# A change to a kernel

A Trainium2 kernel in Tile for eight cores. Each change is traced through the code before it is run; then its result is given, and at the end why.

## The inputs

From the reference program:

~~~python
kernel_name = 'mk_seq_preln_d2_jaxref_r8_7c849b'
~~~

The reference program's inputs, by name, type and shape, before any split over the cores:

~~~text
L0_attn_x: bfloat16 [2, 1024, 512]
L0_attn_Wq: bfloat16 [512, 512]
L0_attn_Wk: bfloat16 [512, 128]
L0_attn_Wv: bfloat16 [512, 128]
L0_attn_Wo: bfloat16 [512, 512]
L0_ffn_kernel: bfloat16 [512, 512]
L0_ffn_bias: bfloat16 [512]
L1_attn_qkv_w: bfloat16 [12288, 512]
L1_attn_out_w: bfloat16 [512, 4096]
L1_attn_gate_w: bfloat16 [4096, 512]
L1_attn_norm_w: bfloat16 [4096]
L1_ffn_W: bfloat16 [512, 512]
L1_ffn_b: bfloat16 [512]
L1_ffn_A: bfloat16 [64, 512]
L1_ffn_B: bfloat16 [512, 64]
L1_ffn_gate_w: bfloat16 [4, 512]
L1_ffn_gate_b: bfloat16 [4]
~~~

## The kernel

This version passes the check below. Parts that the changes do not touch are left out, as marked.

~~~python
import numpy as np
import ml_dtypes
# ... lines 3 to 8 stand in the diff
AX = mybir.AxisListType
G8 = [list(range(8))]
ALLC = ("core_a", "core_b", "hbm")
def input_shard_spec():
    return {
        "L0_attn_Wq": (None, ALLC),
        "L0_attn_Wk": (None, ALLC),
        "L0_attn_Wv": (None, ALLC),
        "L1_attn_qkv_w": (ALLC, None),
        "L1_attn_gate_w": (ALLC, None),
        "L1_attn_out_w": (None, ALLC),
        "L1_attn_norm_w": (ALLC,),
# ... lines 21 to 23 left out
def _tables():
# ... lines 25 to 28 left out
    rope = np.stack(
        [np.concatenate([cos16, sin16], 0), np.concatenate([cos16, cos16], 0), np.concatenate([sin16, sin16], 0)], 1
    )
    rope = np.tile(rope, (4, 1, 1))
# ... lines 33 to 44 left out
    tri = (diff >= 0).astype(np.float64)
    return (
# ... lines 47 to 49 left out
        _bf(np.concatenate([np.eye(128), tri], 1)),
    )
def kernel(tc, ins, outs):
    nc = tc.nc
    out = outs[0]
    rope_np, dec_np, sm_np, id_np = _tables()
    rope_d = nc.inline_tensor(rope_np, name="rope_tab")
    dec_d = nc.inline_tensor(dec_np, name="decay_tab")
    sm_d = nc.inline_tensor(sm_np, name="decay_small")
    id_d = nc.inline_tensor(id_np, name="ident_tri")
    x_d = ins["L0_attn_x"]
    pid = nc.sync.partition_id()
    import contextlib
# ... lines 63 to 69 stand in the diff
        def mm(shape=(128, 512), dt=F32, tag="mm"):
            return ps.tile(list(shape), dt, name=tag, tag=tag, bufs=PSB[tag])
        def r4(shape, name):
            return rp.tile(list(shape), BF, name=name, tag="r4")
        def load(name, shape, src, eng=nc.sync, dt=BF):
            t = cst.tile(shape, dt, name=name)
            eng.dma_start(out=t[:], in_=src)
            return t
        es.enter_context(
            tc.manual_schedule(
                engines={
                    mybir.EngineType.PE,
                    mybir.EngineType.Activation,
                    mybir.EngineType.DVE,
                    mybir.EngineType.Pool,
                    mybir.EngineType.SP,
                }
# ... lines 87 to 128 stand in the diff
        dsm = cst.tile([128, 8], F32, name="dsm")
# ... lines 130 to 138 stand in the diff
        nc.sync.dma_start(out=ag_n[0:64, :], in_=ins["L1_ffn_A"][:, :])
        nc.sync.dma_start(out=ag_n[64:68, :], in_=ins["L1_ffn_gate_w"][:, :])
        lb_n = load("lb_n", [128, 4, 64], ins["L1_ffn_B"].rearrange("(o p) r -> p o r", p=128))
        bias1 = load("bias1", [1, 512], ins["L1_ffn_b"].rearrange("(o n) -> o n", o=1))
        gb = load("gb", [1, 4], ins["L1_ffn_gate_b"].rearrange("(o n) -> o n", o=1))
# ... lines 144 to 222 stand in the diff
                    nc.tensor.matmul(
                        pvv[:, b, :], lhsT=xT[:, k, 128 * b : 128 * b + 128], rhs=wv[:, k, :], start=(k == 0), stop=(k == 3)
                    )
# ... lines 226 to 235 stand in the diff
                    for j in range(4):
                        nc.tensor.matmul(
                            po[:, q, j, :],
                            lhsT=pt[:, j, 128 * q : 128 * q + 128],
                            rhs=VA[bt, hk][:, ck, 0:17],
                            start=(c == 0 and q == 0 and j == 0),
                            stop=(c == nch - 1 and q == 3 and j == 3),
                            skip_group_check=True,
                        )
            prev = None
            for c in range(nch):
                hk, ck = divmod(c, 4)
                off = max(0, 128 * c - 512 * h)
                pt = r4([128, 4, 512], "a_pt")
                for j in range(4):
                    sp = mm(tag="s")
                    nc.tensor.matmul(
                        sp[:, off:512],
                        lhsT=KT[bt, hk][32 * j : 32 * j + 32, 128 * ck : 128 * ck + 128],
                        rhs=qt[32 * j : 32 * j + 32, off:512],
                        start=True,
                        stop=True,
                        tile_position=(32 * j, 0),
                    )
                    nc.scalar.activation(pt[:, j, off:512], sp[:, off:512], ACT.Exp, scale=0.25)
                    if j == 3 and hk == h:
                        nc.gpsimd.tensor_tensor(
                            out=pt[:, :, off : off + 128],
                            in0=pt[:, :, off : off + 128],
                            in1=tri.unsqueeze(1).to_broadcast([128, 4, 128]),
                            op=ALU.mult,
# ... lines 267 to 272 stand in the diff
            yield
            rc = wk2.tile([128, 4, 4], F32, name="a_rc")
            nc.vector.reciprocal(out=rc[:], in_=po[:, :, :, 16])
            ao = wk2.tile([128, 4, 4, 16], BF, name="a_ao", bufs=1)
# ... lines 277 to 282 stand in the diff
                    rec[:],
                    ao[:].rearrange("p b j d -> p b (j d)"),
                    remote_sem=cc.sems[0],
                    rearrange="R (S a) b c -> S (b a) R c",
                )
                cc.wait_inc(cc.sems[0], inc, acquire=[rec[:]])
            REC[bt, h] = rec
            yield
        x2t = {bt: cst.tile([128, 512], F32, name=f"x2_{bt}") for bt in range(2)}
        lb = cst.tile([64, 512], BF, name="lb")
        def norm_bf(src, sl, name, res, eps=1e-5):
            st = wk2.tile([128, 6], F32, name=name + "_st")
            mv = wk2.tile([128, 2], F32, name=name + "_mv")
            nc.vector.bn_stats(out=st[sl, :], in_=src)
            nc.vector.bn_aggr(out=mv[sl, :], in_=st[sl, :])
            r = rstd_of(mv[sl, 1:2], eps, sl, 1)
            yield
            y = wk2.tile([128, 512], BF, name=name + "_y", bufs=1)
            nc.vector.tensor_scalar(
                out=y[sl, :], in0=src, scalar1=mv[sl, 0:1], scalar2=r[sl, 0:1], op0=ALU.subtract, op1=ALU.mult
            )
            res.append(y)
        def stage_b(bt, h):
            rec = REC[bt, h]
            sl = slice(64 * h, 64 * h + 64)
            pt = mm((128, 4, 64), BF)
# ... lines 309 to 320 left out
            def tr(y, name):
                pt = mm((128, 4, 64), BF)
                for k in range(4):
                    nc.tensor.transpose(pt[:, k, :], y[sl, 128 * k : 128 * k + 128], ident[sl, sl])
                yT = wk2.tile([128, 4, 64], BF, name=name, bufs=1)
                nc.vector.tensor_copy(out=yT[:], in_=pt[:])
                return yT
            res = []
# ... lines 329 to 333 left out
            nc.tensor.matmul(p2[sl, :], lhsT=ones[0:1, 0:64], rhs=bias0[0:1, :], start=True, stop=False)
            for k in range(4):
                nc.tensor.matmul(p2[sl, :], lhsT=y1T[:, k, :], rhs=wf[:, k, :], start=False, stop=(k == 3))
            x2 = x2t[bt]
            nc.vector.tensor_tensor(out=x2[sl, :], in0=p2[sl, :], in1=x1[sl, :], op=ALU.add)
            yield from norm_bf(x2[sl, :], sl, "b2", res)
            yield
            hS = tr(res[1], "b_hS")
            hT = r4([128, 8, 4, 4, 16], "b_hR")
            hv = hT[:].rearrange("p r k b a -> p r (k b a)")
            with tc.collective(replica_groups=G8, shared_outs=[hv], sems=1) as cc:
                inc = cc.remote_dma_broadcast_einops(
                    hv, hS[:].rearrange("p k t -> p (k t)"), remote_sem=cc.sems[0], repeat="R p f -> S p R f"
                )
                cc.wait_inc(cc.sems[0], inc, acquire=[hv])
# ... lines 349 to 369 stand in the diff
        def prep_out():
            owT_l = r4([128, 4, 512], "wtmp")
            nws = cst.tile([128, 4], F32, name="nws")
            nc.vector.tensor_scalar(out=nws[:], in0=nw[:], scalar1=0.5, scalar2=None, op0=ALU.mult)
            for j in range(4):
                pt = mm((128, 4, 128), BF)
                for o in range(4):
                    nc.tensor.transpose(pt[:, o, :], ow_n[:, o, 128 * j : 128 * j + 128], ident)
                nc.vector.tensor_scalar(
                    out=owT_l[:, j, :],
                    in0=pt[:].rearrange("p o c -> p (o c)"),
                    scalar1=nws[:, j : j + 1],
                    scalar2=None,
# ... lines 383 to 395 stand in the diff
                for k in range(4):
                    nc.tensor.transpose(pt[:, k, :], w1_n[:, o, 128 * k : 128 * k + 128], ident)
                nc.vector.tensor_copy(out=w1T[:, :, 128 * o : 128 * o + 128], in_=pt[:])
                yield
            pt = mm((128, 4, 68), BF)
            for k in range(4):
                nc.tensor.transpose(pt[:, k, :], ag_n[:, 128 * k : 128 * k + 128], ident[0:68, 0:68])
            nc.vector.tensor_copy(out=agT[:], in_=pt[:])
            yield
            pt = mm((64, 4, 128), BF)
            for o in range(4):
                nc.tensor.transpose(pt[:, o, :], lb_n[:, o, :], ident)
            nc.vector.tensor_copy(out=lb[:], in_=pt[:].rearrange("p o c -> p (o c)"))
            yield
        gbuf = {bt: cst.tile([128, 2, 8, 256], BF, name=f"gbuf{bt}") for bt in range(2)}
        ssr = {bt: cst.tile([128, 8], F32, name=f"ssr{bt}") for bt in range(2)}
        kvst, GS, SSS = {}, {}, {}
        def chunk(n, tanh_silu):
            bt, h, c = n // 8, (n // 4) % 2, n % 4
            hC = HC[bt, h][:, c].rearrange("p k r a -> p k (r a)")
            T = {}
# ... lines 417 to 431 stand in the diff
                if name == "vn":
                    for k in range(4):
                        nc.tensor.matmul(
                            sp[:], lhsT=hC[:, k], rhs=wT[:, k, 2].rearrange("p j d -> p (j d)"), start=(k == 0), stop=(k == 3)
                        )
                else:
                    w = {"qT": wT[:, :, 0], "kT": wT[:, :, 1], "tg": gT[:]}[name]
                    for j in range(4):
                        for k in range(4):
                            nc.tensor.matmul(
                                sp[:, 128 * j : 128 * j + 128], lhsT=w[:, k, j, :], rhs=hC[:, k], start=(k == 0), stop=(k == 3)
                            )
                act(name, sp)
            first = h == 0 and c == 0
            last = h == 1 and c == 3
            def chain():
# ... lines 448 to 462 left out
                if not last:
                    pt = mm((128, 4, 128), BF, tag="ch")
# ... lines 465 to 472 left out
                po = mm((128, 4, 128), tag="ch")
# ... lines 474 to 504 left out
                if c == 3:
                    gb_ = gbuf[bt][:, h]
                    sr = ssr[bt][64 * h : 64 * h + 64, :].unsqueeze(2)
                    with tc.collective(replica_groups=G8, shared_outs=[gb_, sr], sems=1) as cc:
                        i1 = cc.remote_dma_broadcast_einops(
                            sr, sss[:], remote_sem=cc.sems[0], rearrange="R (S a) b c -> S (b a) R c"
                        )
                        i2 = cc.remote_dma_broadcast_einops(
                            gb_,
                            gs[:].rearrange("p s j b a -> p s (j b a)"),
                            remote_sem=cc.sems[0],
                            rearrange="R p S f -> S p R f",
                        )
# ... lines 518 to 600 stand in the diff
            for _ in range(n):
                if next(g, "end") == "end":
                    return False
            return True
# ... lines 605 to 648 stand in the diff
            for i, name in enumerate(("vn", "kT", "qT", "tg")):
                if n < 16:
                    unit(name)
# ... lines 652 to 664 stand in the diff
~~~

## The check

Each version is built for the chip and then run in the instruction-level simulator with its race detector on. The run must end, and the outputs must be finite and agree with the reference within bounds. A version can fail by a data race, a semaphore race, a deadlock, NaN or inf, wrong values, a read of memory that it has not written, or a refusal by the build. The simulator fills memory that was never written with NaN and refuses most reads of bytes that still belong to an earlier tile. Tile gives a tile its slot at its first write; tiles of one tag take their slots in the order in which the code first writes them, while other ready work may be reordered; a deadlock over slots is found when the kernel is built.

## Change 1, to the kernel above

~~~diff
--- before.py
+++ after.py
@@ -3,6 +3,8 @@
 from concourse import mybir
 import concourse.bass as bass
 F32 = mybir.dt.float32
+I32 = mybir.dt.int32
+ET = mybir.EngineType
 BF = mybir.dt.bfloat16
 ACT = mybir.ActivationFunctionType
 ALU = mybir.AluOpType
@@ -63,7 +65,7 @@
     with contextlib.ExitStack() as es:
         cst = es.enter_context(tc.sbuf_pool(name="cst", bufs=1))
         wk2 = es.enter_context(tc.sbuf_pool(name="wk2", bufs=2))
-        rp = es.enter_context(tc.sbuf_pool(name="rp", bufs=14))
+        rp = es.enter_context(tc.sbuf_pool(name="rp", bufs=13))
         wk3 = es.enter_context(tc.sbuf_pool(name="wk3", bufs=4))
         ps = es.enter_context(tc.psum_pool(name="ps", bufs=1))
         PSB = {"s": 2, "acc": 1, "qk": 2, "ch": 2, "mm": 1}
@@ -87,42 +89,49 @@
             )
         )
         xt = {}
-        def load_x(bt, h):
+        def load_x(bt, h, parts=1):
             t = r4([128, 4, 512], "x_in")
-            nc.sync.dma_start(out=t[:], in_=x_d[bt, 512 * h : 512 * h + 512, :].rearrange("(b p) d -> p b d", p=128))
+            w = 4 // parts
+            for i in range(parts):
+                lo = 512 * h + 128 * w * i
+                nc.sync.dma_start(
+                    out=t[:, w * i : w * i + w, :], in_=x_d[bt, lo : lo + 128 * w, :].rearrange("(b p) d -> p b d", p=128)
+                )
             xt[bt, h] = t
-        load_x(0, 0)
-        wq = load("wq", [128, 4, 64], ins["L0_attn_Wq"].rearrange("(k p) n -> p k n", p=128), nc.scalar)
-        wk = load("wk", [128, 4, 16], ins["L0_attn_Wk"].rearrange("(k p) n -> p k n", p=128), nc.scalar)
-        wv = load("wv", [128, 4, 16], ins["L0_attn_Wv"].rearrange("(k p) n -> p k n", p=128), nc.scalar)
-        idt = load("idt", [128, 256], id_d[:, :])
-        ident, tri = idt[:, 0:128], idt[:, 128:256]
-        rope = cst.tile([128, 2, 3, 512], BF, name="rope")
-        nc.sync.dma_start(out=rope[:, 0], in_=rope_d[:, :, 0:512])
-        load_x(0, 1)
-        nc.sync.dma_start(out=rope[:, 1], in_=rope_d[:, :, 512:1024])
-        wo = load("wo", [128, 4, 512], ins["L0_attn_Wo"].rearrange("(k p) n -> p k n", p=128))
-        xres = {bt: cst.tile([128, 512], BF, name=f"xres{bt}") for bt in range(2)}
-        def load_xres(bt):
-            for h in range(2):
-                for b in range(4):
-                    p = 64 * h + 16 * b
-                    v = x_d[bt, 512 * h + 128 * b : 512 * h + 128 * b + 128, :].rearrange("(s a) d -> s a d", s=8)
-                    nc.sync.dma_start(
-                        out=xres[bt][p : p + 16, :], in_=v[bass.ds(pid, 1), :, :].rearrange("s a d -> (s a) d")
-                    )
-        load_xres(0)
-        wf = load("wf", [128, 4, 512], ins["L0_ffn_kernel"].rearrange("(k p) n -> p k n", p=128))
-        bias0 = load("bias0", [1, 512], ins["L0_ffn_bias"].rearrange("(o n) -> o n", o=1))
         wn = []
-        for j in range(4):
+        def load_wn(j):
             t = r4([128, 4, 512], "wtmp")
             nc.sync.dma_start(
                 out=t[:, 0:3, :], in_=ins["L1_attn_qkv_w"][384 * j : 384 * j + 384, :].rearrange("(c p) d -> p c d", p=128)
             )
             nc.sync.dma_start(out=t[:, 3, :], in_=ins["L1_attn_gate_w"][128 * j : 128 * j + 128, :])
             wn.append(t)
+        load_x(0, 0, 4)
+        wq = load("wq", [128, 4, 64], ins["L0_attn_Wq"].rearrange("(k p) n -> p k n", p=128), nc.scalar)
+        wk = load("wk", [128, 4, 16], ins["L0_attn_Wk"].rearrange("(k p) n -> p k n", p=128), nc.scalar)
+        wv = load("wv", [128, 4, 16], ins["L0_attn_Wv"].rearrange("(k p) n -> p k n", p=128), nc.scalar)
+        idt = load("idt", [128, 256], id_d[:, :])
+        ident, tri = idt[:, 0:128], idt[:, 128:256]
+        load_wn(0)
+        rope = cst.tile([128, 2, 3, 512], BF, name="rope")
+        nc.sync.dma_start(out=rope[:, 0], in_=rope_d[:, :, 0:512])
+        load_x(0, 1)
+        nc.sync.dma_start(out=rope[:, 1], in_=rope_d[:, :, 512:1024])
+        load_wn(1)
+        wo = load("wo", [128, 4, 512], ins["L0_attn_Wo"].rearrange("(k p) n -> p k n", p=128))
+        xres = {bt: cst.tile([128, 512], BF, name=f"xres{bt}") for bt in range(2)}
+        def load_xres(bt):
+            v = x_d[bt].rearrange("(hb s a) d -> s hb a d", s=8, a=16)
+            nc.sync.dma_start(out=xres[bt][:], in_=v[bass.ds(pid, 1)].rearrange("s hb a d -> (s hb) a d"))
+        load_xres(0)
         load_x(1, 0)
+        load_wn(2)
+        wf = load("wf", [128, 4, 512], ins["L0_ffn_kernel"].rearrange("(k p) n -> p k n", p=128))
+        bias0 = load("bias0", [1, 512], ins["L0_ffn_bias"].rearrange("(o n) -> o n", o=1))
+        load_wn(3)
+        ow_n = r4([128, 4, 512], "wtmp")
+        nc.sync.dma_start(out=ow_n[:], in_=ins["L1_attn_out_w"].rearrange("(o p) c -> p o c", p=128))
+        nw = load("nw", [128, 4], ins["L1_attn_norm_w"].rearrange("(j p) -> p j", p=128))
         load_x(1, 1)
         dec = cst.tile([128, 2, 4, 128], BF, name="dec")
         nc.sync.dma_start(out=dec[:], in_=dec_d[bass.ds(pid, 1), :, :, :, :].rearrange("c p t j n -> (c p) t j n"))
@@ -130,9 +139,6 @@
         nc.sync.dma_start(out=dsm[:], in_=sm_d[bass.ds(pid, 1), :, :].rearrange("c p j -> (c p) j"))
         dmask, qdec, kdec, bdec = dec[:, 0], dec[:, 1], dsm[:, 0:4], dsm[:, 4:8]
         load_xres(1)
-        ow_n = r4([128, 4, 512], "wtmp")
-        nc.sync.dma_start(out=ow_n[:], in_=ins["L1_attn_out_w"].rearrange("(o p) c -> p o c", p=128))
-        nw = load("nw", [128, 4], ins["L1_attn_norm_w"].rearrange("(j p) -> p j", p=128))
         w1_n = r4([128, 4, 512], "wtmp")
         nc.sync.dma_start(out=w1_n[:], in_=ins["L1_ffn_W"].rearrange("(o p) d -> p o d", p=128))
         ag_n = cst.tile([68, 512], BF, name="ag_n")
@@ -144,79 +150,119 @@
         mhalf = cst.tile([128, 4], F32, name="mhalf")
         nc.gpsimd.memset(mhalf[:], -0.5)
         ones = cst.tile([128, 128], BF, name="ones")
-        nc.gpsimd.memset(ones[:], 1.0)
+        nc.vector.memset(ones[:], 1.0)
+        bones = cst.tile([128, 4], BF, name="bones")
+        nc.vector.memset(bones[:], 0.0)
+        for j in range(4):
+            nc.vector.memset(bones[32 * j : 32 * j + 32, j : j + 1], 1.0)
         VA = {}
         for bt in range(2):
             for h in range(2):
                 VA[bt, h] = cst.tile([128, 4, 32], BF, name=f"va{bt}{h}")
-                nc.gpsimd.memset(VA[bt, h][:], 1.0)
-        wqp = cst.tile([128, 4, 4, 32], BF, name="wqp")
-        wq4 = wq[:].rearrange("p k (j d) -> p k j d", j=4)
+                nc.vector.memset(VA[bt, h][:], 1.0)
+        warm = r4([128, 512], "warm")
+        nc.vector.memset(warm[:], 0.0)
+        wqp = cst.tile([128, 16, 32], BF, name="wqp")
+        wq4 = wq[:].rearrange("p k (j d) -> p (k j) d", j=4)
         wkp = cst.tile([128, 2, 4, 8, 16], BF, name="wkp")
-        for k in range(4):
-            nc.vector.tensor_copy(out=wqp[:, k, :, 0:16], in_=wq4[:, k])
-            nc.vector.tensor_scalar(
-                out=wqp[:, k, :, 16:32:2], in0=wq4[:, k, :, 1::2], scalar1=-1.0, scalar2=None, op0=ALU.mult
-            )
-            nc.vector.tensor_copy(out=wqp[:, k, :, 17:32:2], in_=wq4[:, k, :, 0::2])
-        for k in range(4):
-            nc.vector.tensor_copy(out=wkp[:, 0, k], in_=wk[:, k, :].unsqueeze(1).to_broadcast([128, 8, 16]))
-            nc.vector.tensor_scalar(
-                out=wkp[:, 1, k, :, 0::2],
-                in0=wk[:, k, 1::2].unsqueeze(1).to_broadcast([128, 8, 8]),
-                scalar1=-1.0,
-                scalar2=None,
-                op0=ALU.mult,
-            )
-            nc.vector.tensor_copy(out=wkp[:, 1, k, :, 1::2], in_=wk[:, k, 0::2].unsqueeze(1).to_broadcast([128, 8, 8]))
+        nc.gpsimd.tensor_copy(out=wkp[:, 0], in_=wk[:].unsqueeze(2).to_broadcast([128, 4, 8, 16]))
+        nc.gpsimd.tensor_scalar(
+            out=wkp[:, 1, :, :, 0::2],
+            in0=wk[:, :, 1::2].unsqueeze(2).to_broadcast([128, 4, 8, 8]),
+            scalar1=-1.0,
+            scalar2=None,
+            op0=ALU.mult,
+        )
+        nc.gpsimd.tensor_copy(out=wkp[:, 1, :, :, 1::2], in_=wk[:, :, 0::2].unsqueeze(2).to_broadcast([128, 4, 8, 8]))
+        nc.gpsimd.tensor_copy(out=wqp[:, :, 0:16], in_=wq4)
+        nc.gpsimd.tensor_scalar(out=wqp[:, :, 16:32:2], in0=wq4[:, :, 1::2], scalar1=-1.0, scalar2=None, op0=ALU.mult)
+        nc.gpsimd.tensor_copy(out=wqp[:, :, 17:32:2], in_=wq4[:, :, 0::2])
         def rstd_of(mv, eps, sl, n):
             r = wk3.tile([128, 4], F32, name="rstd")
             nc.vector.tensor_scalar(out=r[sl, 0:n], in0=mv, scalar1=eps, scalar2=None, op0=ALU.add)
             nc.gpsimd.tensor_tensor(out=r[sl, 0:n], in0=r[sl, 0:n], in1=mhalf[sl, 0:n], op=ALU.pow)
             return r
-        KT, QT, REC, HC = {}, {}, {}, {}
-        def a_prep(bt, h):
+        def evict(eng, out, in_, scale=None):
+            if eng == "a":
+                nc.scalar.activation(out, in_, ACT.Copy, scale=1.0 if scale is None else scale)
+            elif scale is None:
+                nc.vector.tensor_copy(out=out, in_=in_)
+            else:
+                nc.vector.tensor_scalar(out=out, in0=in_, scalar1=scale, scalar2=None, op0=ALU.mult)
+        KT, QT, REC, HC, AO, KMX = {}, {}, {}, {}, {}, {}
+        def a_prep(bt, h, ev="vvvv"):
             x = xt[bt, h]
             st = wk2.tile([128, 4, 6], F32, name="a_st")
             mv = wk2.tile([128, 4, 2], F32, name="a_mv")
             for b in range(4):
                 nc.vector.bn_stats(out=st[:, b, :], in_=x[:, b, :])
                 nc.vector.bn_aggr(out=mv[:, b, :], in_=st[:, b, :])
-                yield
+                if b == 1:
+                    yield
             r = rstd_of(mv[:, :, 1], 1e-5, slice(0, 128), 4)
+            yield
+            xn = r4([128, 4, 512], "a_xn")
+            if "a" in ev:
+                nmr = wk2.tile([128, 4], F32, name="a_nmr")
+                nc.vector.scalar_tensor_tensor(
+                    out=nmr[:], in0=mv[:, :, 0], scalar=-1.0, in1=r[:, 0:4], op0=ALU.mult, op1=ALU.mult
+                )
+            for b in range(4):
+                if ev[b] == "a":
+                    nc.scalar.activation(
+                        xn[:, b, :], x[:, b, :], ACT.Identity, bias=nmr[:, b : b + 1], scale=r[:, b : b + 1]
+                    )
+                else:
+                    nc.vector.tensor_scalar(
+                        out=xn[:, b, :],
+                        in0=x[:, b, :],
+                        scalar1=mv[:, b, 0:1],
+                        scalar2=r[:, b : b + 1],
+                        op0=ALU.subtract,
+                        op1=ALU.mult,
+                    )
+                if b == 1:
+                    yield
             yield
             xT = r4([128, 4, 512], "a_xT")
             for b in range(4):
-                xn = wk2.tile([128, 512], BF, name="a_xn")
-                nc.vector.tensor_scalar(
-                    out=xn[:], in0=x[:, b, :], scalar1=mv[:, b, 0:1], scalar2=r[:, b : b + 1], op0=ALU.subtract, op1=ALU.mult
-                )
                 pt = mm((128, 4, 128), BF, tag="qk")
                 for k in range(4):
-                    nc.tensor.transpose(pt[:, k, :], xn[:, 128 * k : 128 * k + 128], ident)
-                nc.vector.tensor_copy(out=xT[:, :, 128 * b : 128 * b + 128], in_=pt[:])
+                    nc.tensor.transpose(pt[:, k, :], xn[:, b, 128 * k : 128 * k + 128], ident)
+                evict(ev[b], xT[:, :, 128 * b : 128 * b + 128], pt[:])
                 yield
             pk, pk2 = mm(tag="ch"), mm(tag="ch")
-            for dst, w in ((pk, wkp[:, 0]), (pk2, wkp[:, 1])):
+            kt = cst.tile([128, 512], BF, name=f"kt{bt}{h}")
+            t12 = wk2.tile([128, 1024], F32, name="a_t12", tag="a_t12", bufs=1)
+            t1, t2 = t12[:, 0:512], t12[:, 512:1024]
+            for i, dst in ((0, pk), (1, pk2)):
                 for k in range(4):
                     nc.tensor.matmul(
-                        dst[:], lhsT=w[:, k].rearrange("p a b -> p (a b)"), rhs=xT[:, k, :], start=(k == 0), stop=(k == 3)
+                        dst[:],
+                        lhsT=wkp[:, i, k].rearrange("p a b -> p (a b)"),
+                        rhs=xT[:, k, :],
+                        start=(k == 0),
+                        stop=(k == 3),
                     )
-            kt = cst.tile([128, 512], BF, name=f"kt{bt}{h}")
-            t1 = wk2.tile([128, 512], F32, name="a_t1", bufs=1)
-            t2 = wk2.tile([128, 512], F32, name="a_t2", bufs=1)
-            nc.vector.tensor_tensor(out=t1[:], in0=pk[:], in1=rope[:, h, 1], op=ALU.mult)
-            yield
+                    if k == 1:
+                        yield
+                nc.vector.tensor_tensor(out=(t1, t2)[i], in0=dst[:], in1=rope[:, h, 1 + i], op=ALU.mult)
+                yield
+            (nc.vector if (bt, h) == (0, 0) else nc.gpsimd).tensor_tensor(out=kt[:], in0=t1, in1=t2, op=ALU.add)
             pq = mm(tag="qk")
             for k in range(4):
                 nc.tensor.matmul(
-                    pq[:], lhsT=wqp[:, k].rearrange("p a b -> p (a b)"), rhs=xT[:, k, :], start=(k == 0), stop=(k == 3)
-                )
-            nc.vector.tensor_tensor(out=t2[:], in0=pk2[:], in1=rope[:, h, 2], op=ALU.mult)
-            nc.gpsimd.tensor_tensor(out=kt[:], in0=t1[:], in1=t2[:], op=ALU.add)
-            yield
-            qt = wk3.tile([128, 512], BF, name="a_qt")
+                    pq[:],
+                    lhsT=wqp[:, 4 * k : 4 * k + 4].rearrange("p a b -> p (a b)"),
+                    rhs=xT[:, k, :],
+                    start=(k == 0),
+                    stop=(k == 3),
+                )
+                if k == 1:
+                    yield
+            qt = cst.tile([128, 512], BF, name=f"qt{bt}{h}")
             nc.vector.tensor_tensor(out=qt[:], in0=pq[:], in1=rope[:, h, 0], op=ALU.mult)
+            yield
             pvv = mm((128, 4, 16), tag="qk")
             for b in range(4):
                 for k in range(4):
@@ -226,10 +272,100 @@
             nc.vector.tensor_copy(out=VA[bt, h][:, :, 0:16], in_=pvv[:])
             KT[bt, h], QT[bt, h] = kt, qt
             yield
+        LIMIT = 60.0
+        def a_flag(bt, h):
+            sqq = wk2.tile([128, 512], BF, name="a_sqq", bufs=1)
+            sqk = wk2.tile([32, 512], BF, name="a_sqk", bufs=1)
+            nc.gpsimd.tensor_tensor(out=sqk[:], in0=KT[bt, h][0:32, :], in1=KT[bt, h][0:32, :], op=ALU.mult)
+            nc.gpsimd.tensor_tensor(out=sqq[:], in0=QT[bt, h][:], in1=QT[bt, h][:], op=ALU.mult)
+            yield
+            pn = mm((128, 20), tag="mm")
+            for b in range(4):
+                nc.tensor.matmul(
+                    pn[:, 4 * b : 4 * b + 4], lhsT=sqq[:, 128 * b : 128 * b + 128], rhs=bones[:], start=True, stop=True
+                )
+                nc.tensor.matmul(
+                    pn[:, 16 + b : 17 + b], lhsT=sqk[:, 128 * b : 128 * b + 128], rhs=ones[0:32, 0:1], start=True, stop=True
+                )
+            mc = wk2.tile([128, 2], BF, name="a_mc")
+            nc.vector.tensor_reduce(out=mc[:, 0:1], in_=pn[:, 0:16], axis=AX.X, op=ALU.max)
+            nc.vector.tensor_reduce(out=mc[:, 1:2], in_=pn[:, 16:20], axis=AX.X, op=ALU.max)
+            yield
+            pf = mm((1, 2, 128), tag="mm")
+            for i in range(2):
+                nc.tensor.matmul(pf[:, i, :], lhsT=mc[:, i : i + 1], rhs=ident, start=True, stop=True)
+            kq = cst.tile([1, 2], F32, name=f"kq{bt}{h}")
+            nc.vector.tensor_reduce(out=kq[:], in_=pf[:], axis=AX.X, op=ALU.max)
+            if h == 1:
+                nc.vector.tensor_tensor(out=kq[:, 1:2], in0=kq[:, 1:2], in1=KMX[bt, 0][:, 1:2], op=ALU.max)
+            KMX[bt, h] = kq
+            fl = wk2.tile([1, 1], F32, name="a_fl")
+            fi = cst.tile([1, 1], I32, name=f"fi{bt}{h}")
+            nc.vector.tensor_tensor(out=fl[:], in0=kq[:, 0:1], in1=kq[:, 1:2], op=ALU.mult)
+            nc.vector.tensor_scalar(out=fi[:], in0=fl[:], scalar1=2.0 * (4.0 * LIMIT) ** 2, scalar2=None, op0=ALU.is_gt)
+            KMX[bt, h, "f"] = fi
+            yield
+        def a_exact(bt, h, ao):
+            pt = mm((128, 4, 128), BF, tag="qk")
+            po = mm((128, 17), tag="mm")
+            sp = mm(tag="s")
+            sn = wk2.tile([128, 1024], F32, name="x_sn", tag="a_t12", bufs=1)
+            pbb = r4([128, 2, 8, 128], "x_pb")
+            pb, pbt = pbb[:, 0], pbb[:, 1]
+            mx = wk2.tile([128, 2], F32, name="x_mx", bufs=1)
+            rc = wk2.tile([128, 1], F32, name="x_rc", bufs=1)
+            nc.tensor.transpose(pt[:, 0, :], tri, ident)
+            neg = wk2.tile([128, 128], F32, name="x_neg", bufs=1)
+            nc.vector.tensor_scalar(out=neg[:], in0=pt[:, 0, :], scalar1=1e30, scalar2=-1e30, op0=ALU.mult, op1=ALU.add)
+            for q in range(4):
+                nb = 4 * h + q + 1
+                for j in range(4):
+                    js = slice(32 * j, 32 * j + 32)
+                    for hk in range(h + 1):
+                        n = min(nb - 4 * hk, 4)
+                        nc.tensor.matmul(
+                            sp[:, 0 : 128 * n],
+                            lhsT=QT[bt, h][js, 128 * q : 128 * q + 128],
+                            rhs=KT[bt, hk][js, 0 : 128 * n],
+                            start=True,
+                            stop=True,
+                            tile_position=(32 * j, 0),
+                        )
+                        full = n - 1 if hk == h else n
+                        if full:
+                            nc.vector.tensor_copy(out=sn[:, 512 * hk : 512 * hk + 128 * full], in_=sp[:, 0 : 128 * full])
+                        if hk == h:
+                            nc.vector.tensor_tensor(
+                                out=sn[:, 512 * hk + 128 * full : 512 * hk + 128 * n],
+                                in0=sp[:, 128 * full : 128 * n],
+                                in1=neg[:],
+                                op=ALU.add,
+                            )
+                    nc.vector.tensor_reduce(out=mx[:, 0:1], in_=sn[:, 0 : 128 * nb], axis=AX.X, op=ALU.max)
+                    nc.vector.tensor_scalar(out=mx[:, 1:2], in0=mx[:, 0:1], scalar1=-0.25, scalar2=None, op0=ALU.mult)
+                    nc.scalar.activation(
+                        pb[:, 0:nb, :].rearrange("p b k -> p (b k)"), sn[:, 0 : 128 * nb], ACT.Exp, bias=mx[:, 1:2], scale=0.25
+                    )
+                    for b0 in range(0, nb, 4):
+                        n = min(nb - b0, 4)
+                        for b in range(n):
+                            nc.tensor.transpose(pt[:, b, :], pb[:, b0 + b, :], ident)
+                        nc.vector.tensor_copy(out=pbt[:, b0 : b0 + n, :], in_=pt[:, 0:n, :])
+                    for b in range(nb):
+                        nc.tensor.matmul(
+                            po[:],
+                            lhsT=pbt[:, b, :],
+                            rhs=VA[bt, b // 4][:, b % 4, 0:17],
+                            start=(b == 0),
+                            stop=(b == nb - 1),
+                        )
+                    nc.vector.reciprocal(out=rc[:], in_=po[:, 16:17])
+                    nc.vector.tensor_scalar(out=ao[:, q, j, :], in0=po[:, 0:16], scalar1=rc[:], scalar2=None, op0=ALU.mult)
         def a_attn(bt, h):
             qt = QT[bt, h]
             po = mm((128, 4, 4, 17), tag="acc")
             nch = 4 * h + 4
+            flag = a_flag(bt, h)
             def pv(c, pt):
                 hk, ck = divmod(c, 4)
                 for q in range(max(0, c - 4 * h), 4):
@@ -267,6 +403,8 @@
                         )
                     if j == 2 and prev is not None:
                         pv(c - 1, prev)
+                    if j == 3 and c < 3:
+                        next(flag)
                     yield
                 prev = pt
             pv(nch - 1, prev)
@@ -277,6 +415,11 @@
             nc.vector.tensor_tensor(
                 out=ao[:], in0=po[:, :, :, 0:16], in1=rc[:].unsqueeze(3).to_broadcast([128, 4, 4, 16]), op=ALU.mult
             )
+            unsafe = nc.values_load(
+                KMX[bt, h, "f"][0:1, 0:1], engines=[ET.PE, ET.Activation, ET.DVE], min_val=0, max_val=1
+            )
+            with tc.If(unsafe > 0):
+                a_exact(bt, h, ao)
             rec = wk2.tile([64, 8, 64], BF, name="a_rec")
             with tc.collective(replica_groups=G8, shared_outs=[rec[:]], sems=1) as cc:
                 inc = cc.remote_dma_broadcast_einops(
@@ -349,21 +492,20 @@
             yield
             yield
             hC = r4([128, 4, 4, 8, 16], "hC")
+            HC[bt, h] = hC
             for b in range(4):
                 nc.vector.tensor_copy(out=hC[:, b], in_=hT[:, :, :, b].rearrange("p r k a -> p k r a"))
                 if b % 2:
                     yield
-            HC[bt, h] = hC
         wT = cst.tile([128, 4, 3, 4, 128], BF, name="wT")
         gT = cst.tile([128, 4, 4, 128], BF, name="gT")
-        def prep_qkv():
-            for j in range(4):
-                for c in range(4):
-                    pt = mm((128, 4, 128), BF, tag="qk")
-                    for k in range(4):
-                        nc.tensor.transpose(pt[:, k, :], wn[j][:, c, 128 * k : 128 * k + 128], ident)
-                    nc.vector.tensor_copy(out=wT[:, :, c, j, :] if c < 3 else gT[:, :, j, :], in_=pt[:])
-                    yield
+        def prep_qkv(j, ev="vvvv", tag="mm"):
+            for c in range(4):
+                pt = mm((128, 4, 128), BF, tag=tag)
+                for k in range(4):
+                    nc.tensor.transpose(pt[:, k, :], wn[j][:, c, 128 * k : 128 * k + 128], ident)
+                evict(ev[c], wT[:, :, c, j, :] if c < 3 else gT[:, :, j, :], pt[:], 0.5)
+                yield
         owT = cst.tile([128, 8, 4, 512], BF, name="owT")
         w1T = cst.tile([128, 4, 512], BF, name="w1T")
         agT = cst.tile([128, 4, 68], BF, name="agT")
@@ -383,13 +525,14 @@
                     op0=ALU.mult,
                 )
                 yield
-            ov = owT[:].rearrange("p r j o -> p r (j o)")
-            with tc.collective(replica_groups=G8, shared_outs=[ov], sems=1) as cc:
-                inc = cc.remote_dma_broadcast_einops(
-                    ov, owT_l[:].rearrange("p j o -> p (j o)"), remote_sem=cc.sems[0], repeat="R p f -> S p R f"
-                )
-                cc.wait_inc(cc.sems[0], inc, acquire=[ov])
-            yield
+            for j in range(4):
+                ov = owT[:, :, j, :]
+                with tc.collective(replica_groups=G8, shared_outs=[ov], sems=1) as cc:
+                    inc = cc.remote_dma_broadcast_einops(
+                        ov, owT_l[:, j, :], remote_sem=cc.sems[0], repeat="R p f -> S p R f"
+                    )
+                    cc.wait_inc(cc.sems[0], inc, acquire=[ov])
+                yield
         def prep_ffn():
             for o in range(4):
                 pt = mm((128, 4, 128), BF)
@@ -417,15 +560,14 @@
             def act(name, sp):
                 t = wk2.tile([128, 512], BF, name="c_" + name)
                 if name == "tg":
-                    nc.scalar.activation(t[:], sp[:], ACT.Tanh, scale=0.5)
+                    nc.scalar.activation(t[:], sp[:], ACT.Tanh)
                     nc.gpsimd.tensor_scalar(out=t[:], in0=t[:], scalar1=1.0, scalar2=None, op0=ALU.add)
                 elif tanh_silu:
                     u = wk2.tile([128, 512], BF, name="c_u")
-                    nc.scalar.activation(u[:], sp[:], ACT.Tanh, scale=0.5)
-                    nc.vector.tensor_scalar(out=u[:], in0=u[:], scalar1=0.5, scalar2=0.5, op0=ALU.mult, op1=ALU.add)
-                    nc.vector.tensor_tensor(out=t[:], in0=u[:], in1=sp[:], op=ALU.mult)
+                    nc.scalar.activation(u[:], sp[:], ACT.Tanh)
+                    nc.vector.scalar_tensor_tensor(out=t[:], in0=u[:], scalar=1.0, in1=sp[:], op0=ALU.add, op1=ALU.mult)
                 else:
-                    nc.scalar.activation(t[:], sp[:], ACT.Silu)
+                    nc.scalar.activation(t[:], sp[:], ACT.Silu, scale=2.0)
                 T[name] = t
             def unit(name):
                 sp = mm(tag="qk")
@@ -518,83 +660,100 @@
                         cc.wait_inc(cc.sems[0], i1 + i2, acquire=[gb_, sr])
                 yield
             return unit, chain
-        def stage_d(bt):
+        def stage_d(bt, half=None):
+            sl = slice(0, 128) if half is None else slice(64 * half, 64 * half + 64)
+            rows = sl.stop - sl.start
+            ss = wk2.tile([128, 1], F32, name="d_ss")
+            nc.vector.tensor_reduce(out=ss[sl], in_=ssr[bt][sl, :], axis=AX.X, op=ALU.add)
+            nc.vector.tensor_scalar(out=ss[sl], in0=ss[sl], scalar1=1.0 / 4096, scalar2=1e-5, op0=ALU.mult, op1=ALU.add)
+            nc.gpsimd.tensor_tensor(out=ss[sl], in0=ss[sl], in1=mhalf[sl, 0:1], op=ALU.pow)
             po = mm(tag="acc")
-            n = 0
-            for R in range(8):
-                for j in range(4):
-                    for h in range(2):
-                        nc.tensor.matmul(
-                            po[64 * h : 64 * h + 64, :],
-                            lhsT=gbuf[bt][:, h, R, 64 * j : 64 * j + 64],
-                            rhs=owT[:, R, j, :],
-                            start=(n == 0),
-                            stop=(n == 31),
-                        )
-                    n += 1
-                if R % 2:
+            nn = 32 if half is None else 16
+            for n in range(nn):
+                for t in range(2):
+                    R, j = n // 4, n % 4
+                    if half is not None:
+                        R += 4 * t
+                    nc.tensor.matmul(
+                        po[64 * t : 64 * t + 64, :],
+                        lhsT=gbuf[bt][:, t if half is None else half, R, 64 * j : 64 * j + 64],
+                        rhs=owT[:, R, j, :],
+                        start=(n == 0),
+                        stop=(n == nn - 1),
+                    )
+                if n % 4 == 3:
                     yield
-            ss = wk2.tile([128, 1], F32, name="d_ss")
-            nc.vector.tensor_reduce(out=ss[:], in_=ssr[bt][:], axis=AX.X, op=ALU.add)
-            nc.vector.tensor_scalar(out=ss[:], in0=ss[:], scalar1=1.0 / 4096, scalar2=1e-5, op0=ALU.mult, op1=ALU.add)
-            nc.gpsimd.tensor_tensor(out=ss[:], in0=ss[:], in1=mhalf[:, 0:1], op=ALU.pow)
             x3 = wk2.tile([128, 512], F32, name="d_x3", bufs=1)
-            nc.vector.scalar_tensor_tensor(out=x3[:], in0=po[:], scalar=ss[:], in1=x2t[bt][:], op0=ALU.mult, op1=ALU.add)
+            if half is None:
+                nc.vector.scalar_tensor_tensor(
+                    out=x3[:], in0=po[:], scalar=ss[:], in1=x2t[bt][:], op0=ALU.mult, op1=ALU.add
+                )
+            else:
+                sc_ = wk2.tile([128, 1], F32, name="d_ss2")
+                other = slice(64 - 64 * half, 128 - 64 * half)
+                nc.vector.tensor_copy(out=sc_[other], in_=ss[sl])
+                nc.vector.scalar_tensor_tensor(
+                    out=x3[sl], in0=po[sl, :], scalar=ss[sl], in1=x2t[bt][sl, :], op0=ALU.mult, op1=ALU.add
+                )
+                nc.vector.scalar_tensor_tensor(
+                    out=x3[sl], in0=po[other, :], scalar=sc_[other], in1=x3[sl], op0=ALU.mult, op1=ALU.add
+                )
             res = []
-            yield from norm_bf(x3[:], slice(0, 128), "d", res)
+            yield from norm_bf(x3[sl, :], sl, "d", res)
             y = res[0]
             yield
             pt = mm((128, 4, 128), BF)
             for k in range(4):
-                nc.tensor.transpose(pt[:, k, :], y[:, 128 * k : 128 * k + 128], ident)
+                nc.tensor.transpose(pt[:, k, 0:rows], y[sl, 128 * k : 128 * k + 128], ident[sl, sl])
             yT = wk2.tile([128, 4, 128], BF, name="d_yT", bufs=1)
-            nc.vector.tensor_copy(out=yT[:], in_=pt[:])
+            nc.vector.tensor_copy(out=yT[:, :, 0:rows], in_=pt[:, :, 0:rows])
             yield
             pa = mm((128, 68), tag="s")
             for k in range(4):
-                nc.tensor.matmul(pa[:], lhsT=yT[:, k, :], rhs=agT[:, k, :], start=(k == 0), stop=False)
-            nc.tensor.matmul(pa[:, 64:68], lhsT=ones[0:1, :], rhs=gb[0:1, :], start=False, stop=True)
+                nc.tensor.matmul(pa[sl], lhsT=yT[:, k, 0:rows], rhs=agT[:, k, :], start=(k == 0), stop=False)
+            nc.tensor.matmul(pa[sl, 64:68], lhsT=ones[0:1, 0:rows], rhs=gb[0:1, :], start=False, stop=True)
             pw = mm(tag="acc")
-            nc.tensor.matmul(pw[:], lhsT=ones[0:1, :], rhs=bias1[0:1, :], start=True, stop=False)
+            nc.tensor.matmul(pw[sl], lhsT=ones[0:1, 0:rows], rhs=bias1[0:1, :], start=True, stop=False)
             for k in range(4):
-                nc.tensor.matmul(pw[:], lhsT=yT[:, k, :], rhs=w1T[:, k, :], start=False, stop=False)
+                nc.tensor.matmul(pw[sl], lhsT=yT[:, k, 0:rows], rhs=w1T[:, k, :], start=False, stop=False)
             yield
             sc = wk2.tile([128, 4], F32, name="d_sc")
-            nc.vector.tensor_copy(out=sc[:], in_=pa[:, 64:68])
+            nc.vector.tensor_copy(out=sc[sl], in_=pa[sl, 64:68])
             mx = wk2.tile([128, 2], F32, name="d_mx")
-            m01, m23 = mx[:, 0:1], mx[:, 1:2]
+            m01, m23 = mx[sl, 0:1], mx[sl, 1:2]
             c_ = wk2.tile([128, 4], F32, name="d_c")
-            nc.vector.tensor_tensor(out=mx[:], in0=sc[:, 0:4:2], in1=sc[:, 1:4:2], op=ALU.max)
+            nc.vector.tensor_tensor(out=mx[sl], in0=sc[sl, 0:4:2], in1=sc[sl, 1:4:2], op=ALU.max)
             m123 = wk2.tile([128, 1], F32, name="d_m123")
             m012 = wk2.tile([128, 1], F32, name="d_m012")
-            nc.vector.tensor_tensor(out=m123[:], in0=m23, in1=sc[:, 1:2], op=ALU.max)
-            nc.vector.tensor_tensor(out=m012[:], in0=m01, in1=sc[:, 2:3], op=ALU.max)
-            nc.vector.tensor_tensor(out=c_[:, 0:1], in0=m123[:], in1=sc[:, 0:1], op=ALU.is_gt)
-            nc.vector.tensor_tensor(out=c_[:, 1:2], in0=m23, in1=m01, op=ALU.is_gt)
-            nc.vector.tensor_tensor(out=c_[:, 2:3], in0=sc[:, 3:4], in1=m012[:], op=ALU.is_gt)
+            nc.vector.tensor_tensor(out=m123[sl], in0=m23, in1=sc[sl, 1:2], op=ALU.max)
+            nc.vector.tensor_tensor(out=m012[sl], in0=m01, in1=sc[sl, 2:3], op=ALU.max)
+            nc.vector.tensor_tensor(out=c_[sl, 0:1], in0=m123[sl], in1=sc[sl, 0:1], op=ALU.is_gt)
+            nc.vector.tensor_tensor(out=c_[sl, 1:2], in0=m23, in1=m01, op=ALU.is_gt)
+            nc.vector.tensor_tensor(out=c_[sl, 2:3], in0=sc[sl, 3:4], in1=m012[sl], op=ALU.is_gt)
             xa = wk2.tile([128, 64], BF, name="d_xa")
-            nc.vector.tensor_copy(out=xa[:, 0:8], in_=pa[:, 0:8])
+            nc.vector.tensor_copy(out=xa[sl, 0:8], in_=pa[sl, 0:8])
             for i, (lo, hi) in enumerate(((8, 16), (16, 32), (32, 64))):
                 nc.vector.tensor_scalar(
-                    out=xa[:, lo:hi], in0=pa[:, lo:hi], scalar1=c_[:, i : i + 1], scalar2=None, op0=ALU.mult
+                    out=xa[sl, lo:hi], in0=pa[sl, lo:hi], scalar1=c_[sl, i : i + 1], scalar2=None, op0=ALU.mult
                 )
             yield
             px = mm((64, 128), BF)
-            nc.tensor.transpose(px[:], xa[:], ident)
+            nc.tensor.transpose(px[:, 0:rows], xa[sl], ident[sl, sl])
             xaT = wk2.tile([64, 128], BF, name="d_xaT")
-            nc.vector.tensor_copy(out=xaT[:], in_=px[:])
-            yield
-            nc.tensor.matmul(pw[:], lhsT=xaT[:], rhs=lb[:], start=False, stop=True)
+            nc.vector.tensor_copy(out=xaT[:, 0:rows], in_=px[:, 0:rows])
+            yield
+            nc.tensor.matmul(pw[sl], lhsT=xaT[:, 0:rows], rhs=lb[:], start=False, stop=True)
             fin = wk2.tile([128, 512], BF, name="d_fin", bufs=1)
-            nc.vector.tensor_tensor(out=fin[:], in0=pw[:], in1=x3[:], op=ALU.add)
-            allf = gbuf[0][:].rearrange("p h r f -> p (h r f)").rearrange("p (r f) -> p r f", r=8)
+            nc.vector.tensor_tensor(out=fin[sl], in0=pw[sl], in1=x3[sl], op=ALU.add)
+            allf = gbuf[0][:].rearrange("p h r f -> p (h r f)").rearrange("p (r f) -> p r f", r=8)[sl]
             with tc.collective(replica_groups=G8, shared_outs=[allf], sems=1) as cc:
-                inc = cc.remote_dma_broadcast_einops(allf, fin[:], remote_sem=cc.sems[0], repeat="R p f -> S p R f")
+                inc = cc.remote_dma_broadcast_einops(allf, fin[sl], remote_sem=cc.sems[0], repeat="R p f -> S p R f")
                 cc.wait_inc(cc.sems[0], inc, acquire=[allf])
-            for hb in range(8):
-                nc.sync.dma_start(
+            for i in range(rows // 16):
+                hb = sl.start // 16 + i
+                (nc.sync if i % 2 == 0 or half is None else nc.scalar).dma_start(
                     out=out[bt, 128 * hb : 128 * hb + 128, :].rearrange("(r a) f -> a r f", a=16),
-                    in_=allf[16 * hb : 16 * hb + 16, :, :],
+                    in_=allf[16 * i : 16 * i + 16, :, :],
                 )
             yield
         def step(g, n=1):
@@ -605,44 +764,87 @@
         def drain(g):
             while step(g):
                 pass
-        def weave(main, *others):
-            while step(main):
-                for g, n in others:
-                    step(g, n)
         def seq(*fs):
             for f in fs:
                 yield from f()
-        drain(a_prep(0, 0))
+        def pause(n):
+            for _ in range(n):
+                yield
+        pwm = mm(tag="s")
+        for i in range(8):
+            nc.tensor.matmul(pwm[:], lhsT=warm[:, 0:128], rhs=warm[:], start=True, stop=True)
+        p00 = a_prep(0, 0, "vava")
+        q0 = prep_qkv(0, "aaaa")
+        step(p00, 2)
+        step(q0, 2)
+        step(p00, 2)
+        step(p00, 4)
         p01 = a_prep(0, 1)
-        weave(a_attn(0, 0), (p01, 1))
+        step(p01, 1)
+        step(p00, 1)
+        step(q0, 1)
+        drain(p00)
+        drain(q0)
+        step(p01, 1)
+        at00 = a_attn(0, 0)
+        for i in range(16):
+            step(at00)
+            if i >= 1:
+                step(p01)
         drain(p01)
         at01 = a_attn(0, 1)
-        preps = seq(prep_qkv, lambda: a_prep(1, 0), lambda: a_prep(1, 1))
-        step(at01, 4)
+        step(at00)
+        step(at01, 3)
+        drain(at00)
+        fill = seq(
+            lambda: prep_qkv(1),
+            lambda: a_prep(1, 0),
+            lambda: prep_qkv(2),
+            lambda: a_prep(1, 1),
+            lambda: prep_qkv(3),
+            prep_out,
+            prep_ffn,
+        )
+        for i in range(4):
+            step(at01)
+            step(fill)
         b00 = stage_b(0, 0)
-        weave(b00, (at01, 2), (preps, 2))
-        weave(at01, (preps, 1))
-        drain(preps)
+        live = True
+        for n in (1, 3, 1, 1, 3, 1):
+            step(b00)
+            for _ in range(n):
+                step(at01)
+                step(fill)
+        step(b00, 2)
+        while step(at01):
+            step(fill, 1)
+        step(fill, 2)
+        step(b00)
         at1 = seq(lambda: a_attn(1, 0), lambda: a_attn(1, 1))
-        lat = seq(lambda: stage_b(0, 1), lambda: stage_b(1, 0), prep_out, prep_ffn, lambda: stage_b(1, 1), lambda: stage_d(0))
-        lat_gate = {"b10": False}
         NT = 4
-        prev = None
-        at_live = True
-        emitted_lat = 0
-        def lat_ready():
+        lat = seq(
+            lambda: stage_b(0, 1),
+            lambda: stage_b(1, 0),
+            lambda: stage_b(1, 1),
+            lambda: pause(4),
+            lambda: stage_d(0),
+            lambda: pause(2),
+            lambda: stage_d(1, 0),
+        )
+        def lat_ready(n):
             if (0, 1) not in HC:
                 return True
-            if (1, 0) not in HC and (1, 0) not in REC:
+            if (1, 0) not in REC:
+                return False
+            if (1, 0) in HC and (1, 1) not in REC:
                 return False
             return True
-        lat_live = True
+        prev = None
         for n in range(17):
-            cur = None
             if n < 16:
                 bt, h = n // 8, (n // 4) % 2
                 while (bt, h) not in HC:
-                    if not lat_ready() or ((1, 1) not in REC and (bt, h) == (1, 1)):
+                    if not lat_ready(n):
                         step(at1)
                     step(lat)
                 unit, chain = chunk(n, n < NT)
@@ -652,13 +854,19 @@
                 if prev is not None:
                     step(prev)
                 if n < NT:
+                    step(fill, 1)
                     step(at1, 3)
                 if n == NT - 1 and i == 3:
+                    drain(fill)
                     drain(at1)
-                if lat_ready() and not (n >= 16):
+                if n == 0 and i == 0:
+                    step(b00)
+                elif n == 0 and i == 1:
+                    drain(b00)
+                elif lat_ready(n) and n < 16:
                     step(lat)
             if prev is not None:
                 drain(prev)
             prev = chain() if n < 16 else None
         drain(lat)
-        drain(stage_d(1))
+        drain(stage_d(1, 1))
~~~

### Trace

1. Hunks, in order.
 - `I32`, `ET`: two names. Pool `rp` drops from 14 slots to 13 (tag "r4").
 - Loads: `load_x` takes `parts`, `load_wn(j)` is spread between loads, `load_xres` becomes one DMA, and `ow_n`, `nw` move earlier.
 - Set-up: `bones` and `warm` are new, `wqp` is reshaped to [128,16,32], and the weight shuffles move to gpsimd.
 - `a_prep`: `xn` becomes an r4 tile, `qt` moves to `cst`, and there are more yields. `evict` is new.
 - `a_flag`, `a_exact`: tags "mm", "qk", "s", "a_t12" and r4; `values_load` and `tc.If` in `a_attn`.
 - `stage_b`: `HC` is set before the copies.
 - `prep_qkv(j)`: one j per call, tag "mm". `prep_out`: four collectives.
 - `act`: the factor 0.5 moves into `wT`, `gT`.
 - `stage_d(bt, half)`: row halves.
 - Driver: `fill` replaces `preps`, and the loop steps `fill`, `b00`, `lat`.

2. r4 slots. First writes are x00, wn0, x01, wn1, x10, wn2, wn3, ow_n, x11, w1_n, `warm`, then xn and xT of (0,0): exactly 13. Does the fourteenth, a `pt` of `a_attn(0, 0)`, have a slot? By then `drain(p00)`, `drain(q0)` and the warm matmuls have used x00, xn, xT, wn0 and `warm` for the last time. Eight loads remain live, leaving five slots for two `pt`, xn01 and xT01. No cycle shows there.

3. Tag "acc" has one buffer. `step(at01,3)` runs before `drain(at00)`. Could `at01` write `po` while `at00` still holds it? Its first `pv` needs `prev is not None` and j == 2 of c = 1, the seventh step. Three steps reach only j = 2 of c = 0, so the order holds.

4. Scale folding. `wT` and `gT` hold half the weight. Silu with `scale=2.0` gives silu(z). For `tanh_silu`, (tanh(z/2)+1)·z/2 = silu(z). Tanh for `tg` gets z/2 directly. All three equal the old values.

5. `a_flag`. `sqq` [128,128] as lhsT with `bones` [128,4] gives [128,4], and `sqk` against `ones[0:32, 0:1]` gives [128,1]. Columns 0..15 and 16..19 of `pn` are all written before the reductions. Three calls at c = 0,1,2 reach the three yields, the last after `KMX[bt, h, "f"] = fi`, so the `values_load` finds its key. The `h == 1` branch reads `KMX[bt, 0]`, set by the earlier half.

6. Early `HC`. Does chunk 0 read columns of `hC` not yet written? `HC[bt, h] = hC` is followed by b = 0 and b = 1 before the first yield. Chunk 0 reads c = 0, and `drain(b00)` at n == 0, i == 1 writes b = 2, 3. Those columns are in place before chunks 2 and 3.

7. Removed block: `drain(preps)` stood before the chunk loop and finished all of `wT`. What now guarantees that `wT` is complete at chunk 0? The steps of `fill` must be counted against what they write.
 - `prep_qkv(j)`: four yields, one per c, writing `wT[:, :, c, j, :]` or `gT[:, :, j, :]`.
 - `a_prep`: stats 2, xn 2, xT 4, the pk/pk2 loop 2 × 2 = 4, `pq` at k == 1 one, after `qt` one, final one: 15.
 - Hence `prep_qkv(1)` is steps 1–4, `a_prep(1,0)` 5–19, `prep_qkv(2)` 20–23, `a_prep(1,1)` 24–38 and `prep_qkv(3)` 39–42.

8. Steps of `fill` before the loop.
 - `for i in range(4)`: 4.
 - `for n in (1, 3, 1, 1, 3, 1)`: 10 inner trips, so 10.
 - `while step(at01): step(fill, 1)`: `a_attn(0,1)` has nch = 8, so 32 yields, one after the last `pv` and one after `REC`: 34. Used already: 3 + 4 + 10 = 17. The loop is true 17 times, so 17.
 - `step(fill, 2)`: 2.
 The sum is 33. Step 33 is the tenth of `a_prep(1,1)`, just after the multiply of `pk`. `prep_qkv(3)` has not begun.

9. Does anything between advance `fill`? The `while (bt, h) not in HC` loop steps only `at1` and `lat`. The left-out lines of `stage_b` can change how long that loop runs, but not the count of `fill`. At n = 0, i = 0 the body runs `unit(name)` first, and `step(fill, 1)` comes after it. So the first unit meets `fill` at 33.

10. That unit is "vn": `rhs=wT[:, k, 2].rearrange("p j d -> p (j d)")`, all four j, 512 columns. Written by then are j = 0 (`q0` drained), j = 1 and j = 2. Columns 384..511, j = 3, have no earlier writer. `wT` is a `cst` tile with no memset, and its only writer is `evict` in `prep_qkv`. Tile orders accesses as the code writes them, so the later write becomes a write after this read and cannot supply it.

11. Middle and later trips: n = 0 takes steps 34–37 after its units, so "kT", "qT" and "tg" of chunk 0 also read unwritten j = 3 blocks. n = 1 takes 38–41: its "vn" reads before step 38, again too soon. c = 2 of j = 3 is written at step 41, after "tg" of n = 1, so "vn" is first whole at n = 2; `gT` j = 3 comes at step 42, after "vn" of n = 2. `drain(fill)` at n == 3 closes nothing for chunks 0 and 1.

12. `stage_d(1, half)`: the second `scalar_tensor_tensor` has `in0=po[other, :]` in PSUM, `scalar=sc_[other]` in SBUF and `in1=x3[sl]` in SBUF. For half 0 the scalar starts at partition 64 and in1 at 0. The Trainium skill's VectorE page says that the compiler back end compares the start partitions of the SBUF inputs of this instruction, the pointer scalar included, and refuses unequal ones. Whether this check's build goes through that verifier is not shown by the printed lines, so a refusal stays possible. The page's hang clause needs two SBUF tensor inputs, which this instruction lacks.

13. PSUM in the halves: t = 0 and t = 1 write partitions 0–63 and 64–127 of one bank. The skill's PSUM page makes zero regions per quadrant, so the two `start` flags do not clear each other.

14. Weighing. The read of `wT` j = 3 by the first "vn" matmul is certain on every schedule and independent of the data. NaN in its product is only the consequence of the fill of unwritten memory. A refusal over the mixed start partitions in `stage_d` would come earlier but depends on an unshown verifier. The forecast is a read of memory never written, with NaN as the next likeliest label.

Verdict before the run: it reads memory that it has not written, or goes out of bounds (chance of passing: 6 in 100).

### Result

The version read memory that it had not written, or went out of bounds.

~~~text
concourse.bass_interp.WorkerFailure: Worker process crashed during simulation: 4 (exit code 1), 8 (exit code 1)
Worker 4 raised RuntimeError: Attempt to read data for sbuf tensor wT_207 (id: 46) accessed memory that's partially uninitialized
(The other workers' errors are in this exception's `raised`, and on stderr.)
~~~

## Trying a fix

Steps 7 to 11 found it: worker 4's `wT_207` is `wT`, whose j = 3 blocks are unwritten while `fill` stands at 33 of the 42 steps that `prep_qkv(3)` needs. The repair supplies nine steps before the loop; putting `prep_qkv(3)` ahead of `a_prep(1, 1)` would leave `QT[1, 1]` unset for `at1`.

~~~diff
--- before.py
+++ after.py
@@ -819,5 +819,5 @@
         while step(at01):
             step(fill, 1)
-        step(fill, 2)
+        step(fill, 11)
         step(b00)
         at1 = seq(lambda: a_attn(1, 0), lambda: a_attn(1, 1))
~~~

`fill` now stands at 42 when chunk 0 starts, so every block of `wT` and `gT` is written before the first "vn". `a_prep(1, 1)` ends at 38, so no "ch" or "qk" tile stays open into the loop. `prep_out` starts at n = 0 instead of n = 2; `owT_l` takes an r4 slot earlier, well within 13. The mixed start partitions in `stage_d(1, half)` and the earlier collectives are the remaining risks. Chance of passing: 82 in 100.

The patched version passed the check.

The pass confirms that nine more steps of `fill` cure the fault: `wT` and `gT` are whole before the first unit (not run on a chip). By count eight would do, since step 42 would still come before "kT" and "tg". The nine steps are no longer spread over chunks 0 to 2, so that interleaving is given up. They might instead go into the `while step(at01)` loop, which was not tried. The run did not test the `QT[1, 1]` remark.

## Why change 1 failed

The deciding rule is the checker's: no read before a write, as the message shows. A write that the code places after a read is ordered behind it and cannot supply it. Before the change, `drain(preps)` ahead of the chunk loop protected these lines. A chip would be harmed too (not run): by the code, chunks 0 and 1 would multiply by whatever SBUF held where the `j` = 3 weights belong.

The trace in hindsight. The forecast was right. Steps 7 to 10 decided it, and their counts hold, as does step 11: "vn" is first whole at n = 2.

One detail of step 6 is false. Nothing in the `while` loop sets `HC[0, 0]`, so the nine steps of `b00` before the chunk loop must have set it. The tenth step, at n == 0, i == 0, then writes b = 2 and 3 at the latest, and `drain(b00)` at i == 1 has none of them left to write. The conclusion of step 6 stands. For the same reason the `while` loop is not entered at n == 0. Step 9 is therefore wrong that the left-out lines of `stage_b` could change how long it runs there; its count of `fill` holds.

The result settles the doubt of step 12 for this check: the run reached simulation, so the build did not refuse the mixed start partitions, and the patched version keeps those lines and passes. The skill's VectorE page says that the compiler back end refuses them; the printed lines do not show whether this check runs that back end. Step 2 counted r4 slots only up to `a_attn(0, 0)`; the pass shows that the later ones fit as well in the patched version.

To carry over. When a drained preparation becomes a generator stepped in between other work, count its yields and the steps it gets before the first consumer, and check that every block this consumer reads has been written by then.
